# A change to a kernel

A Trainium2 kernel in raw Bass. Each change is traced through the code before it is run; then its result is given, and at the end why.

## The inputs

From the reference program:

~~~python
kernel_name = 'mk_conv_preact_d2_conv_nchw384_80dfd4'
~~~

The reference program's inputs, by name, type and shape:

~~~text
x: float32 [1, 384, 192, 192]
L0_conv_w_qkv: float32 [1152, 384]
L0_conv_b_qkv: float32 [1152]
L0_conv_w_dw: float32 [1152, 1, 3, 3]
L0_conv_b_dw: float32 [1152]
L0_conv_w_proj: float32 [384, 384]
L0_conv_b_proj: float32 [384]
L0_conv_temperature: float32 [8, 1, 1]
L0_conv_a1: float32 [1]
L0_conv_a2: float32 [1]
L0_conv_a3: float32 [1]
L0_conv_a4: float32 [1]
L1_conv_w_large: float32 [384, 1, 13, 13]
L1_conv_w_small: float32 [384, 1, 3, 3]
L1_conv_g_l: float32 [384]
L1_conv_b_l: float32 [384]
L1_conv_m_l: float32 [384]
L1_conv_v_l: float32 [384]
L1_conv_g_s: float32 [384]
L1_conv_b_s: float32 [384]
L1_conv_m_s: float32 [384]
L1_conv_v_s: float32 [384]
L1_conv_g_i: float32 [384]
L1_conv_b_i: float32 [384]
L1_conv_m_i: float32 [384]
L1_conv_v_i: float32 [384]
~~~

## The kernel

This version passes the check below. Parts that the changes do not touch are left out, as marked.

~~~python
from contextlib import ExitStack
import concourse.bass as bass
from concourse import mybir
ALU = mybir.AluOpType
ACT = mybir.ActivationFunctionType
AX = mybir.AxisListType
F32 = mybir.dt.float32
F16 = mybir.dt.float16
P = 128
C = 384
CB = C // P
H = W = 192
GROUPS = 32
GC = C // GROUPS
# ... lines 15 to 17 left out
QO = 3 * C // P
# ... lines 19 to 23 left out
HC = C // HEADS
PAIR = 2 * HC
NPAIR = C // PAIR
# ... lines 27 to 30 left out
KL = 13
PAD = KL // 2
KS = 3
TH, TW = 8, 16
TI = H // TH + 1
TJ = W // TW + 1
OI, OJ = H // TH, W // TW
NS, NU = 2, 2
HALF_ROWS = TH // 2
HP = P // 2
XW = TJ * TW
GRP = 16
NG = C // GRP
JX = NU * TW + TW - 1
TCH = TI * GRP * TJ
TIP = 26
BAND = P // GRP
# ... lines 48 to 57 stand in the diff
class Shared:
    pass
def at(step, n):
    return isinstance(step, int) and step == n
def address(eng, elements, size=4):
    if not isinstance(elements, int):
        eng.compute_val(elements * size)
    return elements
def group_affine(nc, tag, stats, member, mean, rstd, ahead=None, offset=None):
    with ExitStack() as ctx:
        def sb(name, shape):
            return ctx.enter_context(nc.sbuf_tensor(f"{tag}_{name}", shape, F32))
        def sem(name):
            return ctx.enter_context(nc.semaphore(f"{tag}_{name}"))
# ... lines 72 to 80 left out
        if ahead is not None:
            block.sync(ahead.first_load)
            block.gpsimd(ahead.masks)
        @block.tensor
        def _(pe):
            pe.wait_ge(chan_ready, CB if offset is None else CB + 1)
# ... lines 87 to 103 left out
        def _(dve):
# ... lines 105 to 114 left out
            if offset is not None:
                V.tensor_tensor(chan[:, :, 0], chan[:, :, 0], offset[:, :], ALU.add).then_inc(chan_ready, 1)
# ... lines 117 to 124 left out
def stage_statistics(nc, x3, stats, wT, whi, wlo, w_large, w_small, norms, kern, scale, shift, ident, place, member, ahead):
    XBUFS = 4
    REC = CHUNK // 512
    with ExitStack() as ctx:
# ... lines 129 to 131 left out
        def sb(name, shape):
            return ctx.enter_context(nc.sbuf_tensor(f"st_{name}", shape, F32))
        def sem(name):
            return ctx.enter_context(nc.semaphore(f"st_{name}"))
        wst = sb("wst", [P, CB, 3 * C])
# ... lines 137 to 141 left out
        made, placed = sem("made"), sem("placed")
# ... lines 143 to 147 left out
        def _(sp):
# ... lines 149 to 155 left out
            ahead.constants(sp)
            with sp.Fori(1, STEPS // XBUFS) as r:
                for i in range(XBUFS):
                    address(sp, (r * XBUFS + i) * CHUNK)
                    sp.wait_ge(x_used, r * XBUFS + i - XBUFS + 1)
                    sp.dma_start(xs[:, i], src[:, :, bass.ds((r * XBUFS + i) * CHUNK, CHUNK)]).then_inc(x_in[i], 16)
            ahead.first_load(sp)
        @block.gpsimd
        def _(gp):
            nc.gpsimd.memset(ident[:, :], 0.0).then_inc(made, 1)
            gp.wait_ge(made, 1)
            nc.gpsimd.affine_select(ident[:, :], ident[:, :], [[-1, P]], ALU.not_equal, 1.0,
                                    base=0, channel_multiplier=1).then_inc(made, 1)
            nc.gpsimd.memset(member[:, :, :], 1.0 / GC).then_inc(made, 1)
# ... lines 170 to 173 left out
            gp.wait_ge(made, 3)
            for b in range(CB):
                view = member[:, b, :].rearrange("p (g k) -> p g k", k=GC)
                nc.gpsimd.affine_select(view, view, [[-GC, GROUPS], [0, GC]], ALU.is_ge, 0.0,
                                        base=b * P, channel_multiplier=1).then_inc(made, 1)
            gp.wait_ge(made, 3 + CB)
            for b in range(CB):
                view = member[:, b, :].rearrange("p (g k) -> p g k", k=GC)
                nc.gpsimd.affine_select(view, view, [[GC, GROUPS], [0, GC]], ALU.is_ge, 0.0,
                                        base=GC - 1 - b * P, channel_multiplier=-1).then_inc(made, 1)
            gp.wait_ge(made, 3 + 2 * CB)
# ... lines 185 to 193 left out
        def _(dve):
# ... lines 195 to 200 left out
            def statistics(r):
                for i in range(XBUFS):
                    dve.wait_ge(x_in[i], r * 16 + 16)
                    for b in range(CB):
                        for k in range(REC):
                            ins = V.bn_stats(
                                stats[:, b, bass.ds((r * XBUFS + i) * REC + k, 1), :].rearrange("p a s -> p (a s)"),
# ... lines 208 to 222 left out
            mid = KL // 2
            for b in range(CB):
                flat = kern[:, b].rearrange("p y x -> p (y x)")
                chained(V.tensor_scalar(flat, flat, sc64[:, 0, b:b + 1], None, ALU.mult))
                inner = kern[:, b, mid - 1:mid + 2, mid - 1:mid + 2]
# ... lines 228 to 230 left out
def qkv_start(nc, ctx, x3, b_qkv, w_dw, b_dw, temp, scales, tq, av):
    def sb(name, shape):
        return ctx.enter_context(nc.sbuf_tensor(f"qk_{name}", shape, F32))
# ... lines 234 to 240 left out
    def constants(sp):
# ... lines 242 to 245 left out
        for s in range(2):
            sp.dma_start(tq[s * HC:(s + 1) * HC, :], t2[s:s + 1, :].broadcast_to([HC, NPAIR]),
                         allow_slow_non_contiguous=True).then_inc(c_in, 16)
        for n, a in enumerate(scales):
            sp.dma_start(av[:, n:n + 1], a.unsqueeze(0).broadcast_to([PAIR, 1]),
                         allow_slow_non_contiguous=True).then_inc(c_in, 16)
    def load(sp, t, b):
        sp.dma_start(xf[:, b], src[:, b, bass.ds(t * CHUNK, CHUNK)]).then_inc(x_in[b], 16)
    def first_load(sp):
        for b in range(CB):
            load(sp, 0, b)
    start = Shared()
    start.xf, start.bq, start.bd, start.wd, start.c_in, start.x_in = xf, bq, bd, wd, c_in, x_in
    start.constants, start.load, start.first_load = constants, load, first_load
    return start
def stage_qkv(nc, start, whi, wlo, mean, rstd, ident, kern, inv_norm, v_dram, toep_dram, edge_dram, gram):
# ... lines 262 to 280 left out
    with ExitStack() as ctx:
        def sb(name, shape, dt=F32):
            return ctx.enter_context(nc.sbuf_tensor(f"qk_{name}", shape, dt))
        def ps(name, shape):
            return ctx.enter_context(nc.psum_tensor(f"qk_{name}", shape, F32))
        def sem(name):
            return ctx.enter_context(nc.semaphore(f"qk_{name}"))
        xf, bq, bd, wd, c_in, x_in = start.xf, start.bq, start.bd, start.wd, start.c_in, start.x_in
        xhi = sb("xhi", [P, 2, HALF, CB, CHUNK], F16)
# ... lines 290 to 296 stand in the diff
        pixT = sb("pixT", [P, NPX + 1, 2, C])
        sx = sb("sx", [P, CB])
        bx = sb("bx", [P, CB])
        nrm = sb("nrm", [P, QK, UNITS])
        tot = sb("tot", [P, 2, QK])
# ... lines 302 to 304 left out
        pad_made, band_made, band_out = sem("pad_made"), sem("band_made"), [sem(f"band_out{b}") for b in range(CB)]
        blank_made, blank_out = sem("blank_made"), sem("blank_out")
# ... lines 307 to 315 left out
        def rows_of(u):
            if at(u, 0):
                return 1, UR - 1
            if at(u, UNITS - 1):
                return 0, LR
            return 0, UR
        def columns_of(u):
            return (LR if at(u, UNITS - 1) else UR) * PW
        def ring(par, o):
            return (QO * par + o) % RING
        def tap_index(u, o, k):
            if at(u, 0) and o == 0 and k <= ROUND // 2:
                return k - 1
            if at(u, UNITS - 1) and o == QO - 1 and k > ROUND // 2:
                return u * ALL + ROUND * o + k - 1
            return u * ALL + ROUND * o + 2 * k - (6 if k > ROUND // 2 else 5)
        def wait_taps(eng, u, o, k=ROUND):
            eng.wait_ge(taps_done, tap_index(u, o, k) + 1)
        def run(eng, step):
            for t in range(2):
                step(t, t % 2)
            with eng.Fori(1, UNITS // 2 - 1) as i:
# ... lines 338 to 342 left out
        def _(sp):
            def load(t, b):
                address(sp, t * CHUNK)
                sp.wait_ge(lo_ready, (t - 1) * CB + b + 1)
                start.load(sp, t, b)
            for b in range(CB):
                load(1, b)
            for b in range(CB):
                load(2, b)
# ... lines 352 to 360 stand in the diff
                    address(sp, u * UX)
                    wait_taps(sp, u, QK + i)
                    n = columns_of(u)
                    sp.dma_start(vdst[:, i, bass.ds(u * UX, n)], dw[:, ring(up, QK + i), 0:n]).then_inc(v_out[i], 16)
                prev = inner or t >= 1
# ... lines 366 to 381 left out
                if inner:
                    for ix in (t * 2 - 4, t * 2 - 3):
                        for b in range(CB):
                            address(sp, ix * (HALF_ROWS * ERUN), 2)
                            sp.wait_ge(late_made, ix * (2 * CB) + 2 * b + 2)
                            for u in range(NU):
                                windows = bass.AP(late, (b * NU + u) * EROWS * TW * 2,
                                                  [[CB * NU * EROWS * TW * 2, P], [TW * 2, HALF_ROWS], [1, ERUN]])
                                sp.dma_start(edge_dram[b * P:(b + 1) * P, u, bass.ds(ix, 1), :, :]
                                             .rearrange("p a y n -> p (a y) n"), windows).then_inc(late_out[b], 16)
            run(sp, step)
            for b in range(CB):
# ... lines 394 to 400 stand in the diff
            HIGH_AT = {0: (0, 0), 1: (0, 1), 2: (0, 2), 17: (1, 0), 18: (1, 1), 21: (1, 2)}
            BAND_AT = {s: (n // 6, n % 6) for n, s in enumerate((5, 6, 7, 9, 10, 11, 22, 23, 25, 27, 29, 31))}
            def norm(t, b):
                act.wait_ge(x_in[b], t * 16 + 16)
                nc.scalar.activation(xf[:, b], xf[:, b], ACT.Identity,
# ... lines 406 to 412 left out
            def bands(ix, n):
                b, part = n // 2, n % 2
                if part == 0 and not at(ix, 0):
                    act.wait_ge(band_out[b], ix * 16)
                window = bass.AP(padw, (b * 2 + part) * KL * JX + ix,
                                 [[CB * 2 * KL * JX, P], [TW, NU], [JX, KL], [1, TW]])
                nc.scalar.activation(band[:, b, :, :, :, part].rearrange("p j x u -> p u j x"), window,
# ... lines 420 to 428 stand in the diff
                                     ACT.Identity, bias=bq[:, o:o + 1], scale=UNSCALE).then_inc(bias_done, 1)
                before, last = (u, o - RING) if o >= RING else (u - 1, o + QO - RING)
                if not (isinstance(before, int) and before < 0):
                    if last < QK:
                        act.wait_ge(tr_done, before * BANKS + 2 * last + 2)
# ... lines 434 to 436 left out
                if not at(u, 0):
# ... lines 438 to 447 left out
            def turned(u, par, o):
                if o == 0 and not at(u, 0):
                    act.wait_ge(gram_done, u)
                qk, b = o // CB, o % CB
                for px, n in ((0, 4), (4, NPX - 4)):
# ... lines 453 to 457 left out
                    if at(u, UNITS - 1) and px > 0:
# ... lines 459 to 462 left out
                nc.scalar.activation(dw[:, ring(par, o), 0:n], dw[:, ring(par, o), 0:n], ACT.Square,
                                     accum_out=nrm[:, o, bass.ds(u, 1)]).then_inc(sq_done, 1)
# ... lines 465 to 474 left out
            def step(t, par, inner=False):
                live, prev = inner or t < UNITS, inner or t >= 1
                for s in range(SLOTS if live else SPILL):
# ... lines 478 to 494 left out
                    if live and s in NORM_AT:
                        ahead, b = NORM_AT[s]
                        if inner or 2 * t + ahead < STEPS:
                            norm(t * 2 + ahead, b)
# ... lines 499 to 506 left out
            for b in range(CB):
                act.wait_ge(band_out[b], 16 * TW)
# ... lines 509 to 511 left out
        def _(gp):
            G = nc.gpsimd
            G.memset(pool[:, :, :, 0:PW + 2:PW + 1], 0.0).then_inc(zeroed, 1)
            G.memset(pool[:, :, 0:2, 1:1 + PW], 0.0).then_inc(zeroed, 1)
            G.memset(pool[:, :, UR + 2, 1:1 + PW], 0.0).then_inc(zeroed, 1)
            G.memset(dw[:, :, 0:PW], 0.0).then_inc(zeroed, 1)
            G.memset(padw[:, :, :, :, :], 0.0).then_inc(pad_made, 1)
            gp.wait_ge(pad_made, 1)
            for b in range(CB):
                inside = [padw[:, b, k, :, TW - 1:TW - 1 + KL] for k in range(2)]
                G.tensor_copy(inside[0], kern[:, b]).then_inc(pad_made, 1)
                gp.wait_ge(pad_made, 2 + 2 * b)
                G.tensor_tensor(inside[1], kern[:, b], inside[0], ALU.subtract).then_inc(pad_made, 1)
            G.memset(blank[:, :], 0.0).then_inc(blank_made, 1)
            G.memset(late[:, :, :, ETAPS:EROWS, :, :], 0.0).then_inc(late_zero, 1)
            gp.wait_ge(pad_made, 1 + 2 * CB)
            def late_taps(ix):
                for b in range(CB):
                    if not at(ix, 0):
                        gp.wait_ge(late_out[b], ix * (16 * NU))
                    for part in range(2):
                        window = bass.AP(padw, (b * 2 + part) * KL * JX + (KL - ETAPS) * JX + ix,
                                         [[CB * 2 * KL * JX, P], [TW, NU], [JX, ETAPS], [1, TW]])
                        G.tensor_copy(late[:, b, :, 0:ETAPS, :, part], window).then_inc(late_made, 1)
            late_taps(0)
            with gp.Fori(1, TW) as ix:
                late_taps(ix)
        @block.vector
        def _(dve):
# ... lines 541 to 552 left out
            def largest(t, s):
                o, j = s // JPO, s % JPO * 2
                if j == 0 and not at(t, 0):
# ... lines 556 to 573 left out
            def step(t, par, inner=False):
                live, prev = inner or t < UNITS, inner or t >= 1
                for s in range(SLOTS if live else SPILL):
                    if live:
                        largest(t, s)
                    if at(t, UNITS) and s == 6:
                        dve.wait_ge(sq_done, UNITS * QK)
                        V.tensor_reduce(tot[:, 0, :], nrm[:, :, :], AX.X, ALU.add).then_inc(fin, 1)
                    if at(t, UNITS) and s == 8:
                        dve.wait_ge(root_done, 1)
                        V.tensor_scalar(tot[:, 1, :], tot[:, 1, :], 1e-12, None, ALU.max).then_inc(fin, 1)
                    if at(t, UNITS) and s == 9:
# ... lines 586 to 600 left out
        def _(pe):
            GRAM_AT = {3: (0, 3), 5: (3, NPX + 1)}
            def transposes(u, par, o):
                wait_taps(pe, u, o)
                for px0, n in ((0, 4), (4, NPX - 4)):
                    bank = 2 * o + (px0 > 0)
                    if not at(u, 0) or bank >= NTB:
# ... lines 608 to 611 left out
                    if px0 > 0 and at(u, UNITS - 1):
# ... lines 613 to 615 left out
            def grams(u, px0, px1):
                last = min(px1, NPX + 1 if at(u, UNITS - 1) else NPX)
                pe.wait_ge(tr_out, u * BANKS + BANKS)
                for px in range(px0, last):
                    m = LAST if px == NPX else P
                    for h in range(NPAIR):
                        first = at(u, 0) and px == 0 and h == 0
                        ins = nc.tensor.matmul(gram[0:PAIR, h * PAIR:(h + 1) * PAIR],
                                               pixT[0:m, px, 0, h * PAIR:(h + 1) * PAIR],
                                               pixT[0:m, px, 1, h * PAIR:(h + 1) * PAIR],
                                               start=first, stop=at(u, UNITS - 1), skip_group_check=True)
                if px1 > NPX:
                    ins.then_inc(gram_done, 1)
            def step(t, par, inner=False):
                live, prev = inner or t < UNITS, inner or t >= 1
                for s in range(SLOTS if live else SPILL):
                    if live:
                        if s < JPO and s % 2 == 0:
                            pe.wait_ge(lo_ready, (t * 2 + s // 2) * CB + CB)
                        if not at(t, 0) or s >= NQB:
# ... lines 636 to 652 left out
def stage_attention(nc, gram, inv_norm, place, tq, av, ident, pt, project):
# ... lines 654 to 656 left out
    with ExitStack() as ctx:
        def sb(name, shape):
            return ctx.enter_context(nc.sbuf_tensor(f"at_{name}", shape, F32))
        def ps(name):
            return ctx.enter_context(nc.psum_tensor(f"at_{name}", [P, 512], F32))
        def sem(name):
            return ctx.enter_context(nc.semaphore(f"at_{name}"))
# ... lines 664 to 700 left out
        def _(act):
            act.wait_ge(knorm, 1)
            nc.scalar.activation(colk[:, :, :].rearrange("p h n -> p (h n)"), kbank[0:PAIR, 0:C],
# ... lines 704 to 711 left out
        def _(dve):
# ... lines 713 to 727 left out
            m = mark(V.tensor_tensor(full[:, :, :], gram[0:PAIR, 0:C].rearrange("p (h n) -> p h n", h=NPAIR),
# ... lines 729 to 731 left out
            mark(V.tensor_tensor(att[:, :, :], full[:, :, 0:HC],
                                 rows[:, 1].unsqueeze(2).broadcast_to([PAIR, NPAIR, HC]), ALU.mult))
            n = mark(V.tensor_tensor(lower[:, :, :], full[:, :, HC:PAIR],
                                     rows[:, 2].unsqueeze(2).broadcast_to([PAIR, NPAIR, HC]), ALU.mult))
# ... lines 736 to 764 left out
            n = mark(V.scalar_tensor_tensor(
                kept[:, :, :, :].rearrange("p k h n -> p k (h n)"), left[:, :, :, :].rearrange("p k h n -> p k (h n)"), TAKEN,
                ex[:, :, :].rearrange("p h n -> p (h n)").unsqueeze(1).broadcast_to([PAIR, NK, NPAIR * HC]),
# ... lines 768 to 773 left out
            n = mark(V.tensor_tensor(coef[:, :, :], coef[:, :, :], av[:, :].unsqueeze(2).broadcast_to([PAIR, NK, NPAIR]),
# ... lines 775 to 777 left out
            n = mark(V.tensor_tensor(weighted, weighted,
                                     coef[:, :, :].rearrange("p k h -> p (k h)").unsqueeze(2)
                                     .broadcast_to([PAIR, NK * NPAIR, HC]), ALU.mult))
# ... lines 781 to 788 left out
            for b, n in ((0, 1), (2, 3)):
                dve.wait_ge(placed, n)
                lo, hi = max(0, (b * P // PAIR) * PAIR), min(C, ((b * P + P - 1) // PAIR + 1) * PAIR)
                V.tensor_copy(pt[:, b, lo:hi], obank[b][:, lo:hi]).then_inc(moved, 1)
        @block.tensor
        def _(pe):
# ... lines 795 to 798 left out
            for n, (h, b, shift) in enumerate(OVERLAP):
                ins = nc.tensor.matmul(kbank[0:PAIR, h * PAIR:(h + 1) * PAIR],
                                       inv_norm[:, CB + b:CB + b + 1].broadcast_to([P, PAIR]),
# ... lines 802 to 812 left out
def project_start(nc, ctx, x3, v_dram, wpT, b_proj, bp):
    def sb(name, shape, dt=F32):
        return ctx.enter_context(nc.sbuf_tensor(f"pr_{name}", shape, dt))
    def sem(name):
        return ctx.enter_context(nc.semaphore(f"pr_{name}"))
    vb = sb("vb", [P, 2, CB, PX])
    xb = sb("xb", [P, 2, CB, CHUNK])
    x1 = sb("x1", [P, 2, CB, TJ, TW, TH])
    wp = sb("wp", [P, CB, C])
# ... lines 822 to 826 left out
    def load(sp, t, par):
        sp.dma_start(vb[:, par], vsrc[:, :, bass.ds(t * PX + PW, PX)]).then_inc(v_in[par], 16)
        sp.dma_start(xb[:, par], src[:, :, bass.ds(t * CHUNK, CHUNK)]).then_inc(x_in[par], 16)
# ... lines 830 to 834 left out
    def padding(gp):
        flat = x1[:, :, :, :, :, :].rearrange("p r b j x y -> p (r b) (j x y)")
        nc.gpsimd.memset(flat[:, :, 0:PAD * TH], 0.0).then_inc(zeroed, 1)
        nc.gpsimd.memset(flat[:, :, (PAD + W) * TH:XW * TH], 0.0).then_inc(zeroed, 1)
        nc.gpsimd.memset(flat[:, 0:CB, PAD * TH:(PAD + W) * TH].rearrange("p b (x y) -> p b x y", y=TH)[:, :, :, 0:PAD],
# ... lines 840 to 845 left out
def stage_project(nc, start, pt, ident, stats, patch_dram):
    NTR = 4
    runs = [(b, j, min(NTR, TJ - j)) for b in range(CB) for j in range(0, TJ, NTR)]
# ... lines 849 to 853 left out
    with ExitStack() as ctx:
        def sb(name, shape, dt=F32):
            return ctx.enter_context(nc.sbuf_tensor(f"pr_{name}", shape, dt))
        def sem(name):
            return ctx.enter_context(nc.semaphore(f"pr_{name}"))
# ... lines 859 to 861 left out
        turned = sb("turned", [P, CB, P, TJ])
# ... lines 863 to 870 left out
        def run(eng, step, head=2, tail=STEPS):
            for t in range(head):
                step(t, t % 2)
            with eng.Fori(head // 2, tail // 2) as i:
# ... lines 875 to 879 left out
        def _(sp):
            def step(t, par, inner=False):
                if inner or t >= 1:
                    for b in range(CB):
                        address(sp, (t - 1) * (GRP * TJ) + b * (P // GRP) * TI * GRP * TJ)
                        sp.wait_ge(tr_out, t * NRUN - NRUN + (b + 1) * RPB)
                        sp.dma_start(
                            patch_dram[:, b * (P // GRP):(b + 1) * (P // GRP), bass.ds(t - 1, 1), :].rearrange("p g a n -> p g (a n)"),
                            turned[:, b].rearrange("p (g c) j -> p g (c j)", c=GRP)).then_inc(stored[b], 16)
                if inner or t + 2 < STEPS:
                    address(sp, (t + 2) * PX + PW)
                    address(sp, (t + 2) * CHUNK)
# ... lines 892 to 897 left out
            for b in range(CB):
                sp.wait_ge(tr_out, STEPS * NRUN + (b + 1) * RPB)
                sp.dma_start(patch_dram[:, b * (P // GRP):(b + 1) * (P // GRP), STEPS, :],
                             turned[:, b].rearrange("p (g c) j -> p g (c j)", c=GRP)).then_inc(stored[b], 16)
# ... lines 902 to 906 left out
        def _(act):
            def evacuate(t, n):
                b, j, k = runs[n]
                if n % RPB == 0 and not at(t, 0):
# ... lines 911 to 928 left out
        def _(dve):
            dve.wait_ge(zeroed, 3)
            def add(par, b, buf, y, row, n):
                out = x1[:, buf, b].rearrange("p j x y -> p (j x) y")[:, PAD:PAD + W, row:row + 2 * n - 1:2]
                x = xb[:, par, b, :].rearrange("p (y x c) -> p y x c", x=PW, c=2)[:, y:y + 2 * n - 1:2]
                low = ybank[b][:, y // 2 * PW:(y // 2 + n) * PW].rearrange("p (y x) -> p y x", y=n)
                return nc.vector.tensor_tensor(out.rearrange("p (x c) y -> p y x c", c=2), x,
                                               low.unsqueeze(3).broadcast_to([P, n, PW, 2]), ALU.add)
            def record(n, b, pixels):
                return nc.vector.bn_stats(stats[:, b, bass.ds(n, 1), :].rearrange("p a s -> p (a s)"), pixels)
            def step(t, par, inner=False):
                if inner or t < STEPS:
                    dve.wait_ge(x_in[par], (t // 2) * 16 + 16 if isinstance(t, int) else (t - par) * 8 + 16)
                    for b in range(CB):
# ... lines 943 to 952 left out
                        if at(t, 0):
                            ins = record(0, b, flat[:, :, PAD:TH])
# ... lines 955 to 967 left out
        def _(pe):
            pe.wait_ge(c_in, 32)
            def patches(t, par, n):
                b, j0, k = runs[n]
                if n % RPB == 0:
                    pe.wait_ge(x1_done, STEPS * CB if at(t, STEPS) else t * CB + b + 1)
                if not (at(t, 0) and n < 2):
# ... lines 975 to 1005 left out
def stage_kernels(nc, kern, scale, shift, mean, rstd, bp, toep_dram, const_dram):
    with ExitStack() as ctx:
        def sb(name, shape, dt=F32):
            return ctx.enter_context(nc.sbuf_tensor(f"kn_{name}", shape, dt))
        def sem(name):
            return ctx.enter_context(nc.semaphore(f"kn_{name}"))
        mid = KL // 2
        inv = sb("inv", [P, CB])
        cst = sb("cst", [P, CB, 3])
        padr = sb("padr", [P, CB, 2, JX], F16)
        row = sb("row", [P, CB, TW, TW, NU, 2], F16)
        link, pad_zero, pad_ready, made, sent, cst_ready, cst_out = (
            sem("link"), sem("pad_zero"), sem("pad_ready"), sem("made"), sem("sent"), sem("cst_ready"), sem("cst_out"))
        block = ctx.enter_context(nc.Block())
        jobs = [(b, part, u) for b in range(CB) for part in range(2) for u in range(NU)]
        def make(eng, who, copy):
            eng.wait_ge(pad_ready, 1)
            for n, (b, part, u) in enumerate(jobs):
# ... lines 1024 to 1043 stand in the diff
            make(gp, 2, nc.gpsimd.tensor_copy)
        @block.vector
        def _(dve):
            V = nc.vector
            count = [0]
            def chained(ins):
# ... lines 1050 to 1054 left out
            centre = kern[:, :, mid, mid]
            chained(V.scalar_tensor_tensor(centre, inv[:, :], SCALE, centre, ALU.mult, ALU.add))
            dve.wait_ge(pad_zero, 1)
            parts = [padr[:, :, k, TW - 1:TW - 1 + KL] for k in range(2)]
            chained(V.tensor_copy(parts[0], kern[:, :, mid, :]))
            V.tensor_tensor(parts[1], kern[:, :, mid, :], parts[0], ALU.subtract).then_inc(pad_ready, 1)
# ... lines 1061 to 1066 left out
def depthwise_start(nc, ctx, patch_dram):
    NTOEP = 8
    def sb(name, shape, dt=F32):
        return ctx.enter_context(nc.sbuf_tensor(f"cv_{name}", shape, dt))
    raw = sb("raw", [P, 2, TI, GRP, TJ])
    toep = sb("toep", [P, NTOEP, KRUN], F16)
    side = sb("side", [P, 4])
    colsel = sb("colsel", [P, 2])
    rowsel = sb("rowsel", [P, TW])
# ... lines 1076 to 1088 stand in the diff
        G.memset(rowsel[:, :], 1.0).then_inc(masked, 1)
        gp.wait_ge(masked, 2)
        G.affine_select(colsel[:, :], colsel[:, :], [[-HP, 2]], ALU.is_ge, 0.0,
                        base=-PAD * HALF_ROWS, channel_multiplier=1).then_inc(masked, 1)
        G.affine_select(rowsel[:, :], rowsel[:, :], [[-HALF_ROWS, TW]], ALU.is_ge, 0.0,
                        base=-HP - (PAD - HALF_ROWS), channel_multiplier=1).then_inc(masked, 1)
        gp.wait_ge(masked, 4)
        G.affine_select(colsel[:, :], colsel[:, :], [[HP, 2]], ALU.is_ge, 0.0,
# ... lines 1097 to 1113 stand in the diff
    FILLS = NBAND * OJ // TPB
    NPIX = OI * OJ
    EI = TI - NS
    with ExitStack() as ctx:
        def sb(name, shape, dt=F32):
            return ctx.enter_context(nc.sbuf_tensor(f"cv_{name}", shape, dt))
        def sem(name):
            return ctx.enter_context(nc.semaphore(f"cv_{name}"))
        raw, toep, side, colsel, rowsel = start.raw, start.toep, start.side, start.colsel, start.rowsel
        raw_in, masked = start.raw_in, start.masked
        norm = sb("norm", [P, 2, CPP, TJ, TI])
        hi = sb("hi", [P, GRP, TJ, TIP], F16)
        lo = sb("lo", [P, GRP, TJ, TIP], F16)
        hi_next = sb("hi_next", [P, GRP, TJ, OI], F16)
        lo_next = sb("lo_next", [P, GRP, TJ, OI], F16)
# ... lines 1129 to 1142 stand in the diff
                                                                  sem("hi_last_done"), sem("lo_last_done"))
        conv_done, res_done, back_done, rows_done = (sem("conv_done"), sem("res_done"), sem("back_done"),
                                                     sem("rows_done"))
        out_done = [sem(f"out_done{i}") for i in range(NBAND)]
        block = ctx.enter_context(nc.Block())
        shift = [(s, u) for s in range(NS) for u in range(NU)]
        def part_of(q):
            return slice(q * CPP, (q + 1) * CPP)
        def free(eng, g, q):
            if not at(g, 0):
                eng.wait_ge(conv_done, g * GRP - GRP + (q + 1) * CPP)
        def run(eng, step, tail=NG):
            step(0, 0)
            step(1, 1)
            with eng.Fori(1, tail // 2) as i:
                step(i * 2, 0, True)
                step(i * 2 + 1, 1, True)
            for g in range(tail, NG + 1):
                step(g, g % 2)
        @block.sync
# ... lines 1163 to 1198 stand in the diff
            STORE_AT = (7, 10, 13)
            SPLIT_AT = {3: 0, 7: 1, 11: 2}
            LAST_AT = {4: 0, 8: 1, 12: 2}
            def store(g, bd):
                act.wait_ge(rows_done, g * FILLS + (bd + 1) * (FILLS // NBAND))
                act.dma_start(out3[bass.ds(g * GRP, GRP), bd * BAND * TH * W:(bd + 1) * BAND * TH * W]
                              .rearrange("c (t n) -> c t n", t=BAND),
                              rows[:, bd].rearrange("p y x -> p (y x)")).then_inc(out_done[bd], 16)
            def split(g, q):
                act.wait_ge(edge_done, g * NPC + q + 1)
                free(act, g, q)
                nc.scalar.activation(hi[:, part_of(q), :, 0:TI].rearrange("p c j i -> p (c j) i"),
                                     norm[:, q % 2].rearrange("p c j i -> p (c j) i"), ACT.Copy).then_inc(hi_done, 1)
            def last_high(g, q):
                act.wait_ge(hi_done, g * NPC + q + 1)
                for u in range(NU):
# ... lines 1215 to 1220 stand in the diff
            act.wait_ge(cst_in, 16)
            def step(g, par, inner=False):
                if not inner and g >= NG:
                    for bd in range(NBAND):
                        store(g - 1, bd)
                    return
                split(g, NPC - 1)
                if inner or g >= 2:
                    act.wait_ge(back_done, g * FILLS - FILLS)
                for c in range(GRP):
                    if (inner or g >= 1) and c in STORE_AT:
                        store(g - 1, STORE_AT.index(c))
                    act.wait_ge(conv_done, g * GRP + c + 1)
                    nc.scalar.activation(res[:, par, :, :, c, :],
                                         cbank[c % NCB][:, 0:NPIX].rearrange("p (j b i) -> p b j i", b=NBAND, j=OJ),
# ... lines 1236 to 1241 stand in the diff
                        last_high(g + 1, LAST_AT[c])
            run(act, step, tail=NG - 2)
            for bd in range(NBAND):
                act.wait_ge(out_done[bd], 16 * NG)
        @block.vector
# ... lines 1247 to 1253 stand in the diff
            V.tensor_scalar(side[:, 1:4:2], side[:, 0:4:2], -1.0, 1.0, ALU.mult, ALU.add).then_inc(side_ready, 1)
            dve.wait_ge(side_ready, 3)
            dve.wait_ge(cst_in, 16)
            def normalise(g, par, q):
                if q == 0:
                    dve.wait_ge(raw_in[par], (g // 2) * 32 + 32 if isinstance(g, int) else (g - par) * 16 + 32)
                piece = norm[:, q % 2]
                for k in range(CPP):
                    c = q * CPP + k
                    V.tensor_scalar(piece[:, k].rearrange("p j i -> p i j"), raw[:, par, :, c, :],
                                    cst[:, bass.ds(g * GRP + c, 1), 0], cst[:, bass.ds(g * GRP + c, 1), 1],
                                    ALU.subtract, ALU.mult).then_inc(norm_done, 1)
                base = g * (NPC * PARTS) + q * PARTS
                dve.wait_ge(norm_done, base + CPP)
                columns = piece[:, :, 0:TJ:TJ - 1, :]
                V.tensor_tensor(columns, columns, side[:, 0:2].unsqueeze(1).unsqueeze(3).broadcast_to([P, CPP, 2, TI]),
                                ALU.mult).then_inc(norm_done, 1)
                dve.wait_ge(norm_done, base + PARTS)
                border = piece[:, :, :, 0:TI:TI - 1].rearrange("p c j i -> p (c j) i")
                V.tensor_tensor(border, border, side[:, 2:4].unsqueeze(1).broadcast_to([P, CPP * TJ, 2]),
                                ALU.mult).then_inc(edge_done, 1)
            def low(g, q):
                dve.wait_ge(hi_done, g * NPC + q + 1)
                dve.wait_ge(edge_done, g * NPC + q + 1)
                V.tensor_tensor(lo[:, part_of(q), :, 0:TI].rearrange("p c j i -> p (c j) i"),
                                norm[:, q % 2].rearrange("p c j i -> p (c j) i"),
                                hi[:, part_of(q), :, 0:TI].rearrange("p c j i -> p (c j) i"),
                                ALU.subtract).then_inc(lo_done, 1)
            def next_rows(g, q):
                V.tensor_copy(hi_next[:, part_of(q)], hi[:, part_of(q), :, 1:1 + OI]).then_inc(hi_next_done, 1)
                dve.wait_ge(lo_done, g * NPC + q + 1)
                V.tensor_copy(lo_next[:, part_of(q)], lo[:, part_of(q), :, 1:1 + OI]).then_inc(lo_next_done, 1)
            def last_low(g, q):
                for u in range(NU):
                    ins = V.tensor_copy(lo_last[u * HP:(u + 1) * HP, part_of(q), :, 0:EI],
                                        lo[0:HP, part_of(q), u:u + OJ, NS:TI])
                ins.then_inc(lo_last_done, 1)
            def bring(g, n):
                dve.wait_ge(back_done, g * FILLS + n + 1)
                bd, q = n // (FILLS // NBAND), n % (FILLS // NBAND)
                if n % (FILLS // NBAND) == 0 and not (at(g, 0)):
                    dve.wait_ge(out_done[bd], g * 16)
                src = bbank[n % NBB][:, :].rearrange("p (t y x) -> p t y x", t=TPB, y=TH)[:, :, ::-1, ::-1]
                dst = rows[:, bd, :, q * TPB * TW:(q + 1) * TPB * TW].rearrange("p y (t x) -> p t y x", t=TPB)
# ... lines 1298 to 1311 left out
            def step(g, par, inner=False):
                back = inner or g >= 1
                live = inner or g < NG
                more = inner or g + 1 < NG
                for kind, n in ((w[0], int(w[1:])) for w in (FIRST if at(g, 0) else ORDER)):
# ... lines 1317 to 1320 left out
                    elif kind == "L" and n == NPC - 1 and live:
                        split(g, n)
                    elif kind == "L" and n < NPC - 1 and more:
                        split(g + 1, n)
            run(dve, step, tail=NG - 2)
        @block.tensor
        def _(pe):
            FIRST_BACK = 2
            def back(g, par, n):
                if not (at(g, 0) and n < NBB):
                    pe.wait_ge(rows_done, g * FILLS + n - NBB + 1)
                bd, q = n // (FILLS // NBAND), n % (FILLS // NBAND)
                for k in range(TPB):
                    ins = nc.tensor.transpose(bbank[n % NBB][:, k * P:(k + 1) * P],
                                              res[:, par, bd, q * TPB + k].rearrange("p c i -> p (c i)"), ident[:, :])
                ins.then_inc(back_done, 1)
# ... lines 1337 to 1343 stand in the diff
                    for k, (part, x) in enumerate(((0, hi), (0, lo), (1, hi))):
                        nc.tensor.matmul(whole, taps[:, 0, u * 2 + part], x[:, c, u:u + OJ, 0:OI],
                                         start=u == 0 and k == 0, stop=False, skip_group_check=True)
                for part, x in ((0, hi_last), (0, lo_last), (1, hi_last)):
                    nc.tensor.matmul(upper, few[:, part], x[:, c, :, 0:EI], start=False, stop=False, skip_group_check=True)
# ... lines 1349 to 1353 left out
            def step(g, par, inner=False):
                live = inner or g < NG
                for c in range(GRP):
                    if live:
                        q = c // CPP
# ... lines 1359 to 1366 stand in the diff
                    f = c - FIRST_BACK
                    if (inner or g >= 1) and 0 <= f < FILLS:
                        if f == 0:
                            pe.wait_ge(res_done, g * GRP)
                        back(g - 1, 1 - par, f)
            run(pe, step)
def mk_conv_kernel(nc, a, out):
    x3 = a["x"].rearrange("a c h w -> (a c) (h w)")
# ... lines 1375 to 1381 stand in the diff
        def sb(name, shape):
            return ctx.enter_context(nc.sbuf_tensor(name, shape, F32))
        ident = sb("ident", [P, P])
        place = sb("place", [P, 2 * P])
        inv_norm = sb("inv_norm", [P, 2 * CB])
        tq, av = sb("temperature", [PAIR, NPAIR]), sb("scales", [PAIR, len(TOPK)])
        member = sb("member", [P, CB, C])
        mean, rstd = sb("mean", [P, CB]), sb("rstd", [P, CB])
        bp = sb("proj_bias", [P, CB])
        kern = sb("kern", [P, CB, KL, KL])
# ... lines 1392 to 1394 left out
        with ExitStack() as gram_bank:
            gram = gram_bank.enter_context(nc.psum_tensor("gram", [P, 512], F32))
            with (nc.sbuf_tensor("whi", [P, CB, 3 * C], F16) as whi, nc.sbuf_tensor("wlo", [P, CB, 3 * C], F16) as wlo):
                with ExitStack() as first:
                    qkv = qkv_start(nc, first, x3, a["b_qkv"], a["w_dw"], a["b_dw"], a["temperature"],
# ... lines 1400 to 1404 left out
                    stage_qkv(nc, qkv, whi, wlo, mean, rstd, ident, kern, inv_norm, v_dram, toep_dram, edge_dram, gram)
            stats = sb("stats1", [P, CB, REC1, 6])
            with ExitStack() as inner:
                pt = inner.enter_context(nc.sbuf_tensor("pt", [P, CB, C], F32))
# ... lines 1409 to 1411 left out
                stage_project(nc, project, pt, ident, stats, patch_dram)
        conv = depthwise_start(nc, ctx, patch_dram)
        group_affine(nc, "g1", stats, member, mean, rstd, conv, bp)
        stage_kernels(nc, kern, scale, shift, mean, rstd, bp, toep_dram, const_dram)
        stage_depthwise(nc, conv, toep_dram, edge_dram, const_dram, ident, out3)
def kernel(**inputs):
# ... lines 1418 to 1423 left out
    for name, value in inputs.items():
# ... lines 1425 to 1430 left out
        handles[short] = nc.dram_tensor(f"in_{short}", value.shape, mb.dt.from_np(value.dtype), kind="ExternalInput").ap()
    out = nc.dram_tensor("out_0", (1, C, H, W), F32, kind="ExternalOutput").ap()
# ... lines 1433 to 1435 left out
~~~

## The check

Each version is built for the chip and then run in the instruction-level simulator with its race detector on. The run must end, and the outputs must be finite and agree with the reference within bounds. A version can fail by a data race, a semaphore race, a deadlock, NaN or inf, wrong values, a read of memory that it has not written, or a refusal by the build. The simulator fills memory that was never written with NaN and refuses most reads of bytes that still belong to an earlier tile. The race detector takes semaphore waits and drains, with what follows from them, as order. Queue order serves between TensorE's matmuls and transposes, except in the row-tile case below; on another engine it does not order a compute instruction's write after an earlier compute instruction's read, whatever the distance. It also counts as data races, when nothing orders them, two engines on one PSUM bank and 32-partition quadrant, reads included; two matmuls from different row tiles of one tiling mode into one bank and quadrant; and two Pool instructions in which different Q7 cores both read or both write the same 16 partitions, the cores being counted from each operand's start partition. A wait on an engine's compute instruction covers its earlier compute instructions. Most reads of SBUF or PSUM bytes last written under another tensor's name are refused, padding included.

## Change 1, to the kernel above

~~~diff
--- before.py
+++ after.py
@@ -48,10 +48,8 @@
 NBAND = OI // BAND
 RUN = TW * NU * 2
 KRUN = NS * TH * RUN
-TOP = HALF_ROWS - 1
-JR = TOP + KL + TOP
-SKIP = TH - HALF_ROWS
-LOWROWS = NS * TH - SKIP
+TOP = (TH - 1, HALF_ROWS - 1)
+JR = TOP[0] + KL
 ETAPS = KL - (TH + 1)
 EROWS = ETAPS + HALF_ROWS - 1
 ERUN = HALF_ROWS * TW * 2
@@ -290,7 +288,7 @@
         xlo = sb("xlo", [P, 2, HALF, CB, CHUNK], F16)
         padw = sb("padw", [P, CB, 2, KL, JX], F16)
         band = sb("band", [P, CB, KL, TW, NU, 2], F16)
-        blank = sb("blank", [P, TOP * RUN], F16)
+        blank = sb("blank", [P, TOP[0] * RUN], F16)
         late = sb("late", [P, CB, NU, EROWS, TW, 2], F16)
         pool = sb("pool", [P, QO, UR + 3, PW + 2])
         dw = sb("dw", [P, RING, LR * PW])
@@ -352,9 +350,9 @@
             sp.wait_ge(blank_made, 1)
             sp.wait_ge(late_zero, 1)
             for b in range(CB):
-                for lo in (0, TOP + KL):
-                    sp.dma_start(toep_dram[b * P:(b + 1) * P, :, lo * RUN:(lo + TOP) * RUN],
-                                 blank[:, :].unsqueeze(1).broadcast_to([P, TW, TOP * RUN])).then_inc(blank_out, 16)
+                for h, lo, n in ((0, 0, TOP[0]), (1, 0, TOP[1]), (1, TOP[1] + KL, JR - TOP[1] - KL)):
+                    sp.dma_start(toep_dram[b * P:(b + 1) * P, h, :, lo * RUN:(lo + n) * RUN],
+                                 blank[:, 0:n * RUN].unsqueeze(1).broadcast_to([P, TW, n * RUN])).then_inc(blank_out, 16)
             def step(t, par, inner=False):
                 def store(i):
                     u, up = t - 1, 1 - par
@@ -394,7 +392,7 @@
                 sp.wait_ge(late_out[b], 16 * NU * TW)
             for i in range(CB):
                 sp.wait_ge(v_out[i], 16 * UNITS)
-            sp.wait_ge(blank_out, 16 * 2 * CB)
+            sp.wait_ge(blank_out, 16 * 3 * CB)
         @block.scalar
         def _(act):
             NORM_AT = {13: (3, 0), 14: (3, 1), 15: (3, 2), 33: (4, 0), 34: (4, 1), 35: (4, 2)}
@@ -420,9 +418,11 @@
                                      ACT.Copy).then_inc(band_made, 1)
                 if part == 1:
                     act.wait_ge(band_made, ix * (2 * CB) + n + 1)
-                    act.dma_start(toep_dram[b * P:(b + 1) * P, bass.ds(ix, 1), TOP * RUN:(TOP + KL) * RUN]
-                                  .rearrange("p a n -> p (a n)"),
-                                  band[:, b].rearrange("p j x u a -> p (j x u a)")).then_inc(band_out[b], 16)
+                    v = toep_dram[b * P:(b + 1) * P, 0, bass.ds(ix, 1), TOP[0] * RUN:JR * RUN].rearrange("p a n -> p (a n)")
+                    act.dma_start(bass.AP(v.tensor, v.offset, [[2 * TW * JR * RUN, P], [TW * JR * RUN - (TOP[0] - TOP[1]) * RUN, 2],
+                                                               [1, KL * RUN]]),
+                                  band[:, b].rearrange("p j x u a -> p (j x u a)").unsqueeze(1)
+                                  .broadcast_to([P, 2, KL * RUN])).then_inc(band_out[b], 16)
             def first_tap(u, par, o):
                 act.wait_ge(max_done, u * SLOTS + JPO * o + JPO)
                 nc.scalar.activation(pool[:, o, 2:2 + UR, 1:1 + PW], pool[:, o, 2:2 + UR, 1:1 + PW],
@@ -1024,20 +1024,24 @@
                 if n % 3 == who:
                     window = bass.AP(padr, (b * 2 + part) * JX + u * TW, [[CB * 2 * JX, P], [1, TW], [1, TW]])
                     copy(row[:, b, :, :, u, part], window).then_inc(made, 1)
+        def send(eng, h):
+            for b in range(CB):
+                eng.dma_start(toep_dram[b * P:(b + 1) * P, h, :, (TOP[h] + mid) * RUN:(TOP[h] + mid + 1) * RUN],
+                              row[:, b].rearrange("p i x u a -> p i (x u a)")).then_inc(sent, 16)
         @block.sync
         def _(sp):
             sp.wait_ge(made, len(jobs))
-            for b in range(CB):
-                sp.dma_start(toep_dram[b * P:(b + 1) * P, :, (TOP + mid) * RUN:(TOP + mid + 1) * RUN],
-                             row[:, b].rearrange("p i x u a -> p i (x u a)")).then_inc(sent, 16)
+            send(sp, 0)
             sp.wait_ge(cst_ready, 1)
             sp.dma_start(const_dram.rearrange("(b p) s -> p b s", p=P), cst[:, :, :],
                          allow_slow_non_contiguous=True).then_inc(cst_out, 16)
-            sp.wait_ge(sent, 16 * CB)
+            sp.wait_ge(sent, 16 * 2 * CB)
             sp.wait_ge(cst_out, 16)
         @block.scalar
         def _(act):
             make(act, 1, lambda o, i: nc.scalar.activation(o, i, ACT.Copy))
+            act.wait_ge(made, len(jobs))
+            send(act, 1)
         @block.gpsimd
         def _(gp):
             nc.gpsimd.memset(padr[:, :, :, :], 0.0).then_inc(pad_zero, 1)
@@ -1076,13 +1080,13 @@
     raw_in = [ctx.enter_context(nc.semaphore(f"cv_raw_in{i}")) for i in range(2)]
     masked = ctx.enter_context(nc.semaphore("cv_masked"))
     PITCH = NG * TI * GRP * TJ
-    def load_group(sp, g, par):
+    def load_half(eng, g, par, h):
+        v = patch_dram[h * HALF_ROWS:h * HALF_ROWS + 1, bass.ds(g, 1), :, :].rearrange("p a i n -> p (a i n)")
+        eng.dma_start(raw[h * HP:(h + 1) * HP, par].rearrange("p i c j -> p (i c j)"),
+                      bass.AP(v.tensor, v.offset, [[TH * PITCH, TW], [PITCH, HALF_ROWS], [1, TI * GRP * TJ]])).then_inc(raw_in[par], 16)
+    def first_load(sp):
         for h in range(2):
-            v = patch_dram[h * HALF_ROWS:h * HALF_ROWS + 1, bass.ds(g, 1), :, :].rearrange("p a i n -> p (a i n)")
-            sp.dma_start(raw[h * HP:(h + 1) * HP, par].rearrange("p i c j -> p (i c j)"),
-                         bass.AP(v.tensor, v.offset, [[TH * PITCH, TW], [PITCH, HALF_ROWS], [1, TI * GRP * TJ]])).then_inc(raw_in[par], 16)
-    def first_load(sp):
-        load_group(sp, 0, 0)
+            load_half(sp, 0, 0, h)
     def masks(gp):
         G = nc.gpsimd
         G.memset(colsel[:, :], 1.0).then_inc(masked, 1)
@@ -1097,17 +1101,15 @@
                         base=HP - 1, channel_multiplier=-1).then_inc(masked, 1)
         G.affine_select(rowsel[:, :], rowsel[:, :], [[HALF_ROWS, TW]], ALU.is_ge, 0.0,
                         base=HP + HALF_ROWS - 1, channel_multiplier=-1).then_inc(masked, 1)
-        G.memset(toep[0:HP, :, 0:SKIP * RUN], 0.0).then_inc(masked, 1)
     start = Shared()
     start.raw, start.toep, start.side, start.colsel, start.rowsel = raw, toep, side, colsel, rowsel
     start.raw_in, start.masked, start.NTOEP = raw_in, masked, NTOEP
-    start.load_group, start.first_load, start.masks = load_group, first_load, masks
+    start.load_half, start.first_load, start.masks = load_half, first_load, masks
     return start
 def stage_depthwise(nc, start, toep_dram, edge_dram, const_dram, ident, out3):
     NTOEP = start.NTOEP
     NPC = 4
     CPP = GRP // NPC
-    NQUAD = NTOEP // CPP
     NCB = 4
     NBB = 3
     TPB = 4
@@ -1129,14 +1131,14 @@
         hi_last = sb("hi_last", [P, GRP, OJ, OI], F16)
         lo_last = sb("lo_last", [P, GRP, OJ, OI], F16)
         cst = sb("cst", [P, C, 3])
-        late = sb("late", [P, NTOEP, ERUN], F16)
+        late = sb("late", [P, GRP, ERUN], F16)
         res = sb("res", [P, 2, NBAND, OJ, GRP, BAND])
         rows = sb("rows", [P, NBAND, TH, W])
         cbank = [ctx.enter_context(nc.psum_tensor(f"cv_cb{i}", [P, 512], F32)) for i in range(NCB)]
         bbank = [ctx.enter_context(nc.psum_tensor(f"cv_bb{i}", [P, 512], F32)) for i in range(NBB)]
         cst_in = sem("cst_in")
         toep_in = [sem(f"toep_in{i}") for i in range(NTOEP)]
-        late_in = [sem(f"late_in{i}") for i in range(NQUAD)]
+        late_in = [sem(f"late_in{i}") for i in range(NPC)]
         side_ready = sem("side_ready")
         norm_done, edge_done, hi_done, lo_done = sem("norm_done"), sem("edge_done"), sem("hi_done"), sem("lo_done")
         hi_next_done, lo_next_done, hi_last_done, lo_last_done = (sem("hi_next_done"), sem("lo_next_done"),
@@ -1163,36 +1165,37 @@
         def _(sp):
             sp.dma_start(cst[:, :, :].rearrange("p c s -> p (c s)"),
                          const_dram.rearrange("c s -> (c s)").unsqueeze(0).broadcast_to([P, C * 3])).then_inc(cst_in, 16)
+            LATE_AT = {NTOEP + 3: (1, 0), NTOEP + 7: (1, 1), 3: (0, 2), 7: (0, 3)}
             def load_taps(g, c):
                 ch = g * GRP + c
                 address(sp, ch * (TW * JR * RUN), 2)
                 if not isinstance(g, int) or ch >= NTOEP:
                     sp.wait_ge(conv_done, ch - NTOEP + 1)
-                v = toep_dram[bass.ds(ch, 1), :, :].rearrange("a i n -> (a i) n")
-                for h, skip in ((0, SKIP * RUN), (1, 0)):
-                    sp.dma_start(toep[h * HP:(h + 1) * HP, c % NTOEP, skip:KRUN],
-                                 bass.AP(v.tensor, v.offset, [[JR * RUN, TW], [RUN, HALF_ROWS], [1, KRUN - skip]])).then_inc(
-                                     toep_in[c % NTOEP], 16)
+                v = toep_dram[bass.ds(ch, 1)].rearrange("a h i n -> (a h i) n")
+                sp.dma_start(toep[:, c % NTOEP, :],
+                             bass.AP(v.tensor, v.offset, [[JR * RUN, 2 * TW], [RUN, HALF_ROWS], [1, KRUN]])).then_inc(
+                                 toep_in[c % NTOEP], 16)
             def load_late(g, q):
                 first = g * GRP + q * CPP
                 address(sp, first * (P * ERUN), 2)
-                sp.dma_start(late[:, q % NQUAD * CPP:(q % NQUAD + 1) * CPP, :],
-                             edge_dram[bass.ds(first, CPP)].rearrange("c u x y n -> (u x y) c n")).then_inc(
-                                 late_in[q % NQUAD], 16)
+                sp.dma_start(late[:, part_of(q), :],
+                             edge_dram[bass.ds(first, CPP)].rearrange("c u x y n -> (u x y) c n")).then_inc(late_in[q], 16)
             def step(g, par, inner=False):
                 for c in range(GRP):
                     if at(g, 0) and c == 2:
-                        start.load_group(sp, 1, 1)
+                        start.load_half(sp, 1, 1, 0)
                     if c == GRP // 2 and (inner or g + 2 < NG):
                         address(sp, (g + 2) * (TI * GRP * TJ))
                         sp.wait_ge(edge_done, g * NPC + NPC)
-                        start.load_group(sp, g + 2, par)
+                        start.load_half(sp, g + 2, par, 0)
                     if inner or g < NG:
                         load_taps(g, c)
-                        if at(g, 0) and c < NQUAD:
+                        if at(g, 0) and c < NPC:
                             load_late(0, c)
-                        if c % CPP == CPP - 1 and not (at(g, 0) and c < NTOEP):
-                            load_late(g, c // CPP)
+                        if c in LATE_AT:
+                            ahead, q = LATE_AT[c]
+                            if (inner or g + ahead < NG) and not (at(g, 0) and ahead == 0):
+                                load_late(g + ahead, q)
             run(sp, step, tail=NG - 2)
         @block.scalar
         def _(act):
@@ -1215,6 +1218,7 @@
                     ins = nc.scalar.activation(hi_last[u * HP:(u + 1) * HP, part_of(q), :, 0:EI],
                                                hi[0:HP, part_of(q), u:u + OJ, NS:TI], ACT.Copy)
                 ins.then_inc(hi_last_done, 1)
+            start.load_half(act, 1, 1, 1)
             for q in range(NPC - 1):
                 split(0, q)
                 last_high(0, q)
@@ -1236,6 +1240,10 @@
                                          ACT.Identity, bias=cst[:, bass.ds(g * GRP + c, 1), 2], scale=UNSCALE).then_inc(res_done, 1)
                     if c == 0:
                         last_high(g, NPC - 1)
+                    if c == GRP // 2 - 3 and (inner or g + 2 < NG):
+                        address(act, (g + 2) * (TI * GRP * TJ))
+                        act.wait_ge(edge_done, g * NPC + NPC)
+                        start.load_half(act, g + 2, par, 1)
                     if c in SPLIT_AT and (inner or g + 1 < NG):
                         split(g + 1, SPLIT_AT[c])
                     if c in LAST_AT and (inner or g + 1 < NG):
@@ -1247,7 +1255,7 @@
         def _(dve):
             V = nc.vector
             PARTS = CPP + 1
-            dve.wait_ge(masked, 7)
+            dve.wait_ge(masked, 6)
             V.tensor_reduce(side[:, 0:1], colsel[:, :], AX.X, ALU.add).then_inc(side_ready, 1)
             V.tensor_reduce(side[:, 2:3], rowsel[:, :], AX.X, ALU.add).then_inc(side_ready, 1)
             dve.wait_ge(side_ready, 2)
@@ -1337,7 +1345,7 @@
             def channel(g, c):
                 bank = cbank[c % NCB]
                 taps = toep[:, c % NTOEP, :].rearrange("p (s m v) -> p s v m", s=NS, m=P)
-                few = late[:, c % NTOEP, :].rearrange("p (m v) -> p v m", v=2)
+                few = late[:, c, :].rearrange("p (m v) -> p v m", v=2)
                 whole = bank[:, 0:NPIX].rearrange("p (j i) -> p j i", j=OJ)
                 upper = bank[0:HP, 0:NPIX].rearrange("p (j i) -> p j i", j=OJ)[:, :, 0:EI]
                 for u in range(NU):
@@ -1359,8 +1367,8 @@
                         if c % CPP == 0:
                             for ready in (hi_next_done, lo_next_done, hi_last_done, lo_last_done):
                                 pe.wait_ge(ready, g * NPC + q + 1)
-                            pe.wait_ge(late_in[q % NQUAD], g * (16 * NPC // NQUAD) + 16 * (q // NQUAD + 1))
-                        pe.wait_ge(toep_in[c % NTOEP], g * (32 * GRP // NTOEP) + 32 * (c // NTOEP + 1))
+                            pe.wait_ge(late_in[q], g * 16 + 16)
+                        pe.wait_ge(toep_in[c % NTOEP], g * (16 * GRP // NTOEP) + 16 * (c // NTOEP + 1))
                         if inner or g >= 1 or c >= NCB:
                             pe.wait_ge(res_done, g * GRP + c - NCB + 1)
                         channel(g, c)
@@ -1375,7 +1383,7 @@
     out3 = out.rearrange("a c h w -> (a c) (h w)")
     v_dram = nc.dram_tensor("v_scratch", [C, VROWS * PW], F32).ap()
     patch_dram = nc.dram_tensor("patch_scratch", [P, NG, TI, GRP * TJ], F32).ap()
-    toep_dram = nc.dram_tensor("toeplitz_scratch", [C, TW, JR * RUN], F16).ap()
+    toep_dram = nc.dram_tensor("toeplitz_scratch", [C, 2, TW, JR * RUN], F16).ap()
     edge_dram = nc.dram_tensor("toeplitz_edge_scratch", [C, NU, TW, HALF_ROWS, ERUN], F16).ap()
     const_dram = nc.dram_tensor("constant_scratch", [C, 3], F32).ap()
     with ExitStack() as ctx:
~~~

### Trace

1. The diff, in its order.
   - Constants: `TOP` becomes (7, 3), `JR` becomes 20. `SKIP` and `LOWROWS` go.
   - `blank` grows to 7*64 F16.
   - Blank stores: three per b instead of two. The `blank_out` target becomes 16*3*CB.
   - `bands`: one DMA from `band` writes both halves of `toep_dram`.
   - `stage_kernels`: the middle row is sent for h=0 by sync and h=1 by scalar. The `sent` target is 96.
   - `load_group` becomes `load_half`; the toep memset goes, and `masked` drops from 7 to 6.
   - `late` in the depthwise stage has 16 slots, `late_in` has 4 semaphores, and `LATE_AT` is new.
   - `load_taps`: one 128-partition DMA.
   - ACT loads half 1 of `raw`.
   - PE waits: `late_in` g*16+16, `toep_in` in steps of 16.
   - `toep_dram` is [C, 2, TW, 1280].

2. Is the Toeplitz content the same? RUN = 16*2*2 = 64 and KRUN = 2*8*64 = 1024, or 16 rows. Old half 0 held zero for rows 0..3, then T[y+m-4] for row m. T had zeros in 0..2, taps in 3..15 and zeros in 16..18. New half 0 reads T0[y+m], with zeros in 0..6 and taps in 7..19. For m>=4, T0[y+m] = T[y+m-4]. For m<4, y+m is at most 6, which is zero. Half 1 reads T1[y+m] with taps at 3..15, at most row 18, as before. The content is equal.

3. Is every DRAM row written? Blanks: h=0 rows 0..6; h=1 rows 0..2 and 16..19 (n = 20-3-13 = 4). Bands: h=0 rows 7..19 and h=1 rows 3..15. Together they cover 20 rows of each half without overlap. `blank[:, 0:n * RUN]` is at most 448 wide, the new size. Three DMAs per b give 144 = 16*3*3, the awaited value.

4. The band AP. `v` starts at h=0, row ix, element 448. The h step is 16*1280 - 4*64, which lands on h=1, row ix, element 192 = 3*64. The partition step 2*16*1280 is one channel. For ix=15 the h=1 run ends at (16+15)*1280+192+832, which is 40704 of 40960: inside. The source is [P, 2, 832] by broadcast, and 13*16*2*2 = 832. A source may repeat. Its steps stay inside one partition row. It is still one DMA per (b, ix), so `band_out[b]` gains 16 per trip. The rewrite waits for ix*16 and the end waits for 16*16: both unchanged and right.

5. `stage_kernels`. There are 12 jobs, and `made` reaches 12 from three engines. Scalar waits for the full 12 after its own `make`, so `row` is complete before it is read. Rows TOP[h]+mid are 13 and 9, each the sixth tap row of its half. Three DMAs per engine give 96, and `sp.wait_ge(sent, 16 * 2 * CB)` is the full total, so no partial count can meet it. The Trainium skill (DMA: Bandwidth & Descriptors) states that only the full count means all data has landed; 96 needs all six. The earlier band writes of these rows were awaited in `stage_qkv`.

6. `load_taps`. The source is [[1280, 32], [64, 4], [1, 1024]], where 32 rows are (h, x). Destination partition p = (h*16+x)*4+y = h*64+x*4+y, the old placement. The last end is 31*1280+192+1024 = 40896 <= 40960. Does `address(sp, ch * (TW * JR * RUN), 2)` break it, since a channel is now twice that long? `address` only calls `compute_val` and its result is not used by `load_taps`. The DMA takes `v.offset` from `bass.ds(ch, 1)` on the new shape. The stale expression costs time, not correctness.

7. Toep counts. One DMA per slot use: channel (g, c) waits for 32g + 16*(c//8+1). g=0,c=0 gives 16; g=0,c=8 gives 32; g=1,c=0 gives 48; g=23,c=15 gives 768 = 48 uses*16. Reuse waits for `conv_done` ch-7, so slot ch-8 has been consumed, and PE had waited for its fill. Two fills never mix. The whole slot is now written by DMA, so the removed memset leaves no unwritten bytes.

8. `masked`. Two memsets give 2, the two first selects 4 (the printed `gp.wait_ge(masked, 4)`), and the last two 6. The dve wait for 6 is met. No other wait for 7 is printed.

9. `late` reuse has no wait of its own. Is it guarded? Each `load_late` follows `load_taps(g, c)` on sync.
   - c=11 loads (g+1, 0): the taps wait was g*16+4, so channels 0..3 of g are done.
   - c=15 loads (g+1, 1): g*16+8, so 4..7 are done.
   - c=3 loads (g, 2): g*16-4 = (g-1)*16+12, so 8..11 of g-1 are done.
   - c=7 loads (g, 3): g*16, so 12..15 are done.

   All four close. At g=0, c=0..3 loads q=0..3 into fresh slots, and c=3, 7 are skipped by `not (at(g, 0) and ahead == 0)`. At g=1, q=0 and 1 came from step 0, q=2 and 3 from step 1. At g=21 (inner) g+1 is 22. At g=22 c=11 loads group 23. At g=23 g+1 is 24 and is skipped. So `late_in[q]` gets one 16 per group, matching g*16+16.

10. Can this order deadlock? PE at (g, 8) needs the load at sync c=3, which needs only conv_done g*16-4. PE at (g, 12) needs c=7, which needs g*16. PE at (g, 0) needs the load of step g-1, c=11. Each depends on strictly earlier channels.

11. `raw` halves. Group 0 is loaded twice by sync in `first_load`. Group 1 gets half 0 from sync at c=2 and half 1 from ACT at once: 32 on `raw_in[1]`. For g+2, ACT waits `edge_done` g*4+4 at c=5, and sync the same at c=8. That edge follows all normalise reads of group g, which followed the full 32-step wait on `raw_in[par]`. Old and new increments cannot mix, and WAR is ordered. Does ACT block? Its `split(g, NPC - 1)` at the start of the step already waited for the same g*4+4. The Fori reaches g=21, so g+2 = 23; steps 22 and 23 skip. Step g=24 returns early. Half 1 begins at patch row 4 through the same v as before. ACT is a legal HWDGE issuer and the `raw` destination is SBUF.

12. Space. Depthwise: raw 41600, toep 16384, masks 88, norm 10400, hi/lo 21632, next 19968, last 18432, cst 4608, late 4096, res 36864, rows 18432, total 192504 bytes. Printed persistent tensors add about 8.3 KB, so about 200.8 KB of about 212.8 KB, with `stats1` (REC1 left out) beside it. The growth is 2048. In the qkv stage `blank` grows by 512 bytes; RING, HALF and other sizes are left out, so that total cannot be formed. It may be tight.

13. Weighing. Layout, counts and reuse all close. The riskiest new access is the unguarded `late` refill, closed by `sp.wait_ge(conv_done, ch - NTOEP + 1)` in the preceding `load_taps`. Second is the shared `raw_in`, closed by `edge_done`. What remains is unseen space in the qkv stage and unseen uses of the removed constants. The forecast is a pass.

Verdict before the run: it passes the check (chance of passing: 86 in 100).

### Result

The version passed the check. It also gave the right result on a Trainium2 chip.

## Why change 1 passed

A near version deadlocked:

~~~text
DeadlockException: Deadlock detected!
simulate(): machine quiescent with 46 timeline(s) still parked — deadlock:
  core 0 I-11055: parked on SemWait { wait: SyncWait { sync_type: semaphore, id: 220, ant_name: Some("cv_conv_done"), wait_mode: sem_ge_imm, wait_value: Some(1), wait_reg: None }, receive_overhead_ns: 0 }
  core 0 I-11693: parked on SemWait { wait: SyncWait { sync_type: semaphore, id: 220, ant_name: Some("cv_conv_done"), wait_mode: sem_ge_imm, wait_value: Some(1), wait_reg: None }, receive_overhead_ns: 8 }
[cut]
~~~

From that version to this one:

~~~diff
--- before.py
+++ after.py
@@ -1369,5 +1369,5 @@
                                 pe.wait_ge(ready, g * NPC + q + 1)
                             pe.wait_ge(late_in[q], g * 16 + 16)
-                        pe.wait_ge(toep_in[c % NTOEP], g * (32 * GRP // NTOEP) + 32 * (c // NTOEP + 1))
+                        pe.wait_ge(toep_in[c % NTOEP], g * (16 * GRP // NTOEP) + 16 * (c // NTOEP + 1))
                         if inner or g >= 1 or c >= NCB:
                             pe.wait_ge(res_done, g * GRP + c - NCB + 1)
~~~

The place most easily broken is the count on `toep_in`. The change turns two DMAs per slot fill into one, so each fill adds 16 instead of 32. The PE wait must shrink with it, and it does: `g * (16 * GRP // NTOEP) + 16 * (c // NTOEP + 1)`. For g=0, c=0 it asks for 16, which the first fill gives; for g=23, c=15 it asks for 736+32=768, which is 48 fills of 16.

The near version differs only there, keeping 32 in both places. At g=0, c=0 PE would wait for 32 on `toep_in[0]`. The second fill of slot 0 is channel 8, and before it sync runs `sp.wait_ge(conv_done, ch - NTOEP + 1)`, which is 1. PE never finishes channel 0, so `conv_done` stays at 0.

The message shows two waits parked on `cv_conv_done` at 1. They are likely this sync wait and ACT's `act.wait_ge(conv_done, g * GRP + c + 1)` at g=0, c=0; the message names no engine, and the PE wait is not in the printed part.

The rule comes from the code: a wait must not ask for more than the fills issued without its own progress can give. The old 32 was right for two DMAs per fill.

The trace in hindsight. The forecast was right. Step 7 decided it by counting one 16 per fill against the PE wait; its values 16, 32, 48 and 768 recount correctly. Step 9's refill bounds also hold.

Step 5 says "each the sixth tap row of its half": `mid` is index 6, the seventh of 13. Step 11 says "Group 0 is loaded twice": `first_load` loads each half once. Neither touches the verdict.

Step 6 guessed that the stale `address` expression only "costs time"; the pass settles that it builds and gives right values, not its cost. Step 12's open space doubt in the qkv stage is settled too, since the build succeeded. Steps 7 and 9 rest on the `conv_done` increment, and step 5 on the vector engine's share of `made`, in left-out lines.

To carry over. When a change merges several DMAs on one semaphore into one, recount every wait on it for the first fill, and check whether the next fill itself waits on the consumer.
